# A change to a kernel

A Trainium2 kernel in raw Bass. Each change is traced through the code before it is run; then its result is given, and at the end why.

## The inputs

From the reference program:

~~~python
kernel_name = 'mk_xattn_ffn_d2_seqx_r4_bee8a3'
~~~

The reference program's inputs, by name, type and shape:

~~~text
x: float32 [16, 256, 256]
ctx_1024: float32 [16, 77, 256]
L0_ffn_gate_w: float32 [16, 256]
L0_ffn_gate_b: float32 [16]
L0_ffn_We1: float32 [16, 256, 128]
L0_ffn_be1: float32 [16, 128]
L0_ffn_We2: float32 [16, 128, 256]
L0_ffn_be2: float32 [16, 256]
L0_ffn_We3: float32 [16, 256, 128]
L0_ffn_be3: float32 [16, 128]
L0_ffn_ws1: float32 [256, 256]
L0_ffn_bs1: float32 [256]
L0_ffn_ws2: float32 [256, 256]
L0_ffn_bs2: float32 [256]
L0_ffn_ws3: float32 [256, 256]
L0_ffn_bs3: float32 [256]
L1_xattn_w_sim: float32 [768]
L1_xattn_b_sim: float32 [1]
L1_xattn_W_qv: float32 [1024, 256]
L1_xattn_b_qv: float32 [256]
L1_ffn_centroids: float32 [8, 256]
L1_ffn_ln_g: float32 [8, 256]
L1_ffn_ln_b: float32 [8, 256]
L1_ffn_w1: float32 [8, 1024, 256]
L1_ffn_b1: float32 [8, 1024]
L1_ffn_w2: float32 [8, 256, 1024]
L1_ffn_b2: float32 [8, 256]
~~~

## The kernel

This version passes the check below. Parts that the changes do not touch are left out, as marked.

~~~python
from contextlib import ExitStack
import numpy as np
import concourse.bass as bass
from concourse import mybir
ALU = mybir.AluOpType
ACT = mybir.ActivationFunctionType
AX = mybir.AxisListType
F32 = mybir.dt.float32
I32 = mybir.dt.int32
U32 = mybir.dt.uint32
P = 128
B, S, D = 16, 256, 256
C = 77
TOK = B * S
NT = TOK // P
TPB = S // P
KD = D // P
# ... lines 18 to 27 left out
C_ID, C_TRI, C_ONE, C_IOTA = 0, 128, 256, 384
C_WIDE = C_IOTA + 256
# ... lines 30 to 40 left out
def flat2(ap):
    return ap.rearrange("p a n -> p (a n)")
E0, K0, I0 = 16, 2, 128
GRP = 4
U0 = 4
NTL0 = -(-((TOK * K0 + E0 * (P - 1)) // P) // (2 * U0)) * 2 * U0
# ... lines 47 to 55 stand in the diff
    chain(dve.tensor_reduce(top, v, AX.X, ALU.max))
    chain(dve.tensor_tensor(t3, v, wide(top), ALU.is_ge))
    chain(dve.tensor_tensor(t3, t3, rev.unsqueeze(1).to_broadcast([P, NT, ne]), ALU.mult))
    chain(dve.tensor_reduce(t1, t3, AX.X, ALU.min))
    chain(dve.tensor_tensor(oh, rev.unsqueeze(1).to_broadcast([P, NT, ne]), wide(t1), ALU.is_equal))
def assign_slots(dve, chain, r, ohs, slots, ne, rank_ps, tot_ps, s_mask, s_rank):
    totE, cum, sst, cnt, ti, tl, tend, delta, red = (r[n] for n in (
        "totE", "cum", "sst", "cnt", "ti", "tl", "tend", "delta", "red"))
    t3 = r["t3"]
    if len(ohs) == 2:
        chain(dve.tensor_tensor(r["mask"], ohs[0], ohs[1], ALU.add))
    dve.engine_nop().then_inc(s_mask, 1)
# ... lines 68 to 83 left out
    for oh, slot in zip(ohs, slots):
# ... lines 85 to 87 left out
def assign_tiles(dve, chain, r, etile, ne, ntl, cst):
    cmp, tend = r["cmp"], r["tend"]
    chain(dve.tensor_tensor(cmp, tend[0:1, :].unsqueeze(1).to_broadcast([1, ntl, ne]),
                            cst[0:1, C_IOTA:C_IOTA + ntl].unsqueeze(2).to_broadcast([1, ntl, ne]), ALU.is_le))
    chain(dve.tensor_reduce(r["tsum"], cmp, AX.X, ALU.add))
    chain(dve.tensor_scalar(etile, r["tsum"], float(ne - 1), None, ALU.min))
class Chain:
    def __init__(self, eng, sem, base=0):
        self.eng, self.sem, self.base, self.n = eng, sem, base, 0
    def __call__(self, ins):
        self.n += 1
        ins.then_inc(self.sem, 1)
        self.eng.wait_ge(self.sem, self.base + self.n)
# ... lines 101 to 103 left out
def build(nc, top, a, out):
    def sb(ctx, name, shape, dt=F32):
        return ctx.enter_context(nc.sbuf_tensor(name, shape, dt))
    def pb(ctx, name, shape, dt=F32):
        return ctx.enter_context(nc.psum_tensor(name, shape, dt))
    def sem(name):
        return top.enter_context(nc.semaphore(name))
    cst = sb(top, "cst", [P, C_WIDE])
    ident = cst[:, C_ID:C_ID + P]
    xres = sb(top, "xres", [P, NT, D])
    ctx_all = sb(top, "ctx_sb", [P, B, D])
    ctx_sb = ctx_all[0:C, :, :]
    mv = sb(top, "mv", [P, NT, 2])
    rstd = sb(top, "rstd", [P, NT])
    nmr = sb(top, "nmr", [P, NT])
    st6 = sb(top, "st6", [P, NT, 6])
    lnt = sb(top, "lnt", [P, 3, NT])
    rows_mem = [sb(top, f"rows{g}", [P, 4, D + 2]) for g in range(2)]
    rows = [m[:, :, 0:D] for m in rows_mem]
# ... lines 123 to 126 left out
    def load_stats(dve, load_sems, s_st):
        per = NT // len(load_sems)
        for c in range(len(load_sems)):
            dve.wait_ge(load_sems[c], 16)
            for u in range(per):
                dve.bn_stats(st6[:, c * per + u, :], xres[:, c * per + u, :]).then_inc(s_st, 1)
        dve.wait_ge(s_st, NT)
    def moments(chain, dve):
        even, odd = st6[:, :, 0:3], st6[:, :, 3:6]
        mean, var, half, sq = mv[:, :, 0], mv[:, :, 1], lnt[:, 0, :], lnt[:, 1, :]
# ... lines 137 to 142 left out
    def norm_tile(dve, dst, t):
        return dve.tensor_scalar(dst, flat2(xres[:, bass.ds(t, 1), :]), rstd[:, bass.ds(t, 1)], nmr[:, bass.ds(t, 1)],
                                 ALU.mult, ALU.add)
    def rstd_steps(dve, chain, s_var, s_root):
        ve, t0, t1 = lnt[:, 0, :], lnt[:, 1, :], lnt[:, 2, :]
        dve.tensor_scalar(ve, mv[:, :, 1], EPS, None, ALU.add).then_inc(s_var, 1)
        dve.wait_ge(s_root, 1)
        chain(dve.reciprocal(t1, t0))
        chain(dve.tensor_tensor(t1, ve, t1, ALU.mult))
        chain(dve.tensor_tensor(t1, t1, t0, ALU.add))
        chain(dve.tensor_scalar(t1, t1, 0.5, None, ALU.mult))
        chain(dve.reciprocal(rstd[:, :], t1))
# ... lines 155 to 165 stand in the diff
                sp.dma_start(v[:, c:c + w], zbuf[:, 0:w]).then_inc(s_zero, 16)
    with ExitStack() as warp_sems:
        old_sems = []
        def warp_sem(name):
            old_sems.append(warp_sems.enter_context(nc.semaphore(name)))
# ... lines 171 to 178 left out
def phase_warp(nc, a, k):
    sb, pb, sem = k["sb"], k["pb"], k["warp_sem"]
    cst, ident, xres, rstd, nmr, lnt, st6 = (k[n] for n in ("cst", "ident", "xres", "rstd", "nmr", "lnt", "st6"))
    x_tok, s_cst = k["x_tok"], k["s_cst"]
    with ExitStack() as ctx:
        ctx_sb = k["ctx_sb"]
        DSK = RPL * STEPS * WCOL
        RSK = (RPL + 1) * SKEW
        CH = (LANES - 1) * RPL * S
        arena = sb(ctx, "w_arena", [P, max(DSK + RSK, CH)])
# ... lines 189 to 204 left out
        xn = [k["rows"][u][:, 0:TPB, :] for u in range(2)]
        xT = [sb(ctx, f"w_xT{u}", [P, KD, S]) for u in range(2)]
# ... lines 207 to 219 left out
        x_in = [sem(f"w_x_in{c}") for c in range(4)]
# ... lines 221 to 223 left out
        s_tp, s_xT, s_sq, s_dd, s_d2 = (sem("w_" + n) for n in ("tp", "xT", "sq", "dd", "d2"))
# ... lines 225 to 230 left out
        s_corner, s_st2 = k["sem"]("w_corner"), sem("w_st2")
# ... lines 232 to 234 left out
        def _(sp):
            sp.dma_start(cst[:, :], a["cst"]).then_inc(s_cst, 16)
            for c in range(4):
                sp.dma_start(xres[:, 8 * c:8 * c + 8, :], x_tok[:, 8 * c:8 * c + 8, :]).then_inc(x_in[c], 16)
# ... lines 239 to 379 left out
            def fetch(b, u):
                for i in range(TPB):
                    k["norm_tile"](dve, xn[u][:, i, :], b * TPB + i)
                dve.tensor_copy(path[u][:, :], flat2(ctx_sb[:, bass.ds(b, 1), :])).then_inc(s_ctp, 1)
            def turned(b, u):
                dve.wait_ge(s_tp, b + 1)
                dve.tensor_copy(xT[u][:, :, :], tpx[u][:, :, :]).then_inc(s_xT, 1)
                dve.wait_ge(s_cT, b + 1)
                dve.tensor_copy(cT[u][:, :, :], tpc[u][:, :, 0:C]).then_inc(s_cTs, 1)
# ... lines 389 to 487 left out
    sb, pb, sem = k["sb"], k["pb"], k["sem"]
    cst, ident, xres, rstd, nmr, lnt = (k[n] for n in ("cst", "ident", "xres", "rstd", "nmr", "lnt"))
    xs, ys, rows, slots, wk = (k[n] for n in ("xs0", "ys0", "rows", "slots", "wk"))
    NE, G4 = E0, E0 // GRP
    NG = TOK // 512
# ... lines 493 to 497 left out
        b2 = sb(ctx, "e_b2", [P, NE, D])
# ... lines 499 to 505 left out
        xT = sb(ctx, "e_xT", [P, NG, KD * 512])
# ... lines 507 to 509 left out
        arena = sb(ctx, "e_arena", [P, 3072])
        shared_buf = [sb(ctx, f"e_sh{i}", [P, 1024]) for i in range(2)]
        gsh, ssh = ([buf[:, 512 * i:512 * i + 512] for i in range(KD)] for buf in shared_buf)
        gate_xT = [buf[:, :].rearrange("p (c k n) -> p c k n", c=2, k=KD) for buf in shared_buf]
# ... lines 514 to 517 left out
        yo, sg, gT = expert_buf(2048, 1024), expert_buf(4096, 512), expert_buf(5120, 512)
        big = [arena[:, 512 * i:512 * i + 512].rearrange("p (t e) -> p t e", e=NE) for i in range(6)]
        sr, scb, oh1, oh2, t3, mask = big[0], big[1], big[2], big[3], big[4], big[5]
        score_T = [arena[0:NE, 512 * (1 + u):512 * (2 + u)] for u in range(2)]
        small = sb(ctx, "e_small", [P, 8, NT * G4])
        em = sb(ctx, "e_em", [P, NE])
        mx, t1 = small[:, 0, 0:NT], small[:, 1, 0:NT]
        etile = sb(ctx, "e_etile", [1, NTL0 // U0], I32)
# ... lines 526 to 528 left out
             "cum": scb.rearrange("p t e -> p (t e)").rearrange("p (e t) -> p e t", e=NE), "sst": sb(ctx, "e_sst", [P, NE + 1])[:, :],
             "ti": sb(ctx, "e_ti", [P, NE], I32)[:, :], "red": small[:, 2, 0:NT],
             "cmp": arena[0:1, 0:NTL0 * NE].rearrange("p (t e) -> p t e", e=NE), "tsum": sb(ctx, "e_tsum", [1, NTL0])[:, :],
             "words": sb(ctx, "e_words", [1, NTL0 // U0])[:, :]}
        for i, n in enumerate(("cnt", "tl", "tend", "delta")):
            r[n] = small[:, 3 + i, 0:NE]
        bank = [pb(ctx, f"e_bank{u}", [P, 512]) for u in range(8)]
        w_in = [sem(f"e_w_in{i}") for i in range(5)]
# ... lines 537 to 540 left out
        sct = [sem(f"e_sct{u}") for u in range(8)]
        x_in = [sem(f"e_x_in{g}") for g in range(2)]
# ... lines 543 to 546 left out
        s_sT, s_back = sem("e_sT"), sem("e_back")
# ... lines 548 to 553 left out
        def first_weights(g, u, e, j):
            cols = slice(j * I0, (j + 1) * I0)
            return w13_now[g][:, u, :, cols], flat2b(w13[:, :, bass.ds(e, 1), cols])
# ... lines 557 to 628 left out
            def turned(g, u):
                for c in range(2):
                    act.wait_ge(s_tp, g * 2 + c + 1)
                    act.copy(flat3(xT4[:, bass.ds(g, 1), :, c * 256:(c + 1) * 256]),
                             bank[2 * u + c][:, :].rearrange("p (k n) -> p k n", k=KD)).then_inc(s_xTall, 1)
            def scores_out(g, u):
                act.wait_ge(s_gs, g + 1)
                act.copy(score_T[u], bank[6 + u][0:NE, :]).then_inc(s_sT, 1)
# ... lines 637 to 657 left out
            def turned_in(h, g):
                for u in range(U0):
                    act.wait_ge(s_xt, first(h, g) + u + 1)
                    act.copy(xinT[g][:, u, :, :], bank[4 * g + u][:, 0:D].rearrange("p (k n) -> p k n", k=KD)).then_inc(s_xe, 1)
# ... lines 662 to 702 left out
            def scores(g, u):
                pe.wait_ge(s_xT, g * 2 + 2)
                for kb in range(KD):
                    ins = pe.matmul(bank[6 + u][0:NE, :].rearrange("p (c n) -> p c n", c=2), gw[:, kb, :], gate_xT[u][:, :, kb, :],
                                    start=(kb == 0), stop=(kb == KD - 1))
                ins.then_inc(s_gs, 1)
            def scores_ready(g, fresh=False):
                if not fresh:
                    pe.wait_ge(s_gate, g - 1)
                pe.wait_ge(s_sT, g + 1)
            def turn_scores(g, u):
                for i in range(4):
                    ins = pe.transpose(bank[4 + u][:, i * NE:(i + 1) * NE], score_T[u][:, i * P:(i + 1) * P], ident[0:NE, 0:NE])
                ins.then_inc(s_back, 1)
# ... lines 717 to 789 left out
            def out_rows(h, g):
                es = experts(pe, h, g)
                for u in range(U0):
                    pe.wait_ge(s_g, first(h, g) + u + 1)
                    pe.matmul(bank[4 * g + u][:, 0:D], gT[g][:, u, :], flat2(w2[:, bass.ds(es[u], 1), :]), start=True, stop=True).then_inc(s_yp, 1)
# ... lines 795 to 813 left out
            def normal(g, u):
                for i in range(4):
                    ins = k["norm_tile"](dve, rows[u][:, i, :], g * 4 + i)
                    if i % 2 == 1:
                        ins.then_inc(s_xn, 1)
            def turned(g, u):
                for c in range(2):
                    dve.wait_ge(s_xTall, g * 2 + c + 1)
                    dve.tensor_copy(gate_xT[u][:, c, :, :], flat3(xT4[:, bass.ds(g, 1), :, c * 256:(c + 1) * 256])).then_inc(s_xT, 1)
            def scores(g, u):
                dve.wait_ge(s_back, g + 1)
                dve.tensor_copy(sr[:, bass.ds(g * 4, 4), :], bank[4 + u][:, 0:4 * NE].rearrange("p (t e) -> p t e", e=NE)).then_inc(s_gate, 1)
# ... lines 826 to 887 left out
                k["norm_tile"](dve, stage[t % 8], t).then_inc(s_row, 1)
# ... lines 889 to 919 left out
            chain(dve.tensor_reduce(r["words"], packed, AX.X, ALU.add))
            chain(dve.tensor_copy(etile[:, :], r["words"]))
# ... lines 922 to 931 left out
            def results(h, g, es, fresh=False):
                if not fresh:
                    dve.wait_ge(y_out[g], h * 16)
                for u in range(U0):
                    dve.wait_ge(s_yp, first(h, g) + u + 1)
                    dve.tensor_tensor(yo[g][:, u, :], bank[4 * g + u][:, 0:D], flat2(b2[:, bass.ds(es[u], 1), :]), ALU.add).then_inc(s_yo, 1)
# ... lines 938 to 952 left out
def phase_xattn(nc, a, k):
    sb, sem = k["sb"], k["sem"]
    pb = k["pb"]
    cst, ident, xres, st6, rows, slots, wk = (k[n] for n in ("cst", "ident", "xres", "st6", "rows", "slots", "wk"))
    ones = cst[:, C_ONE:C_ONE + P]
    TPP = 2 * TPB
    with ExitStack() as ctx:
        ctx_sb = k["ctx_sb"]
# ... lines 961 to 974 left out
        xn, hcT, hqT, prT, wp = (four(n, s) for n, s in (("xn", [P, TPB, D]), ("hcT", [P, KD, S]), ("hqT", [P, KD, S]),
                                                         ("prT", [P, KD, S]), ("wp", [P, KD, D])))
        A, Ck, Dk, O = ([pb(ctx, f"a_{n}{u}", [P, 512]) for u in range(2)] for n in "ACDO")
        CT = 2 * P
        w_in = [sem(f"a_w_in{i}") for i in range(2)]
# ... lines 980 to 1064 left out
                def piece(u, i):
                    if before is not None:
                        last(before, 1 - g, u, i, used)
# ... lines 1068 to 1141 left out
        def _(dve):
            CHAIN = 10
            def combine(p):
# ... lines 1145 to 1149 left out
                for u in range(TPP):
                    t = p * TPP + u
                    xt = flat2(xres[:, bass.ds(t, 1), :])
# ... lines 1153 to 1166 left out
                dve.tensor_tensor(ln[:, 4, :], ln[:, 1, :], ln[:, 2, :], ALU.add).then_inc(q["var"], 1)
# ... lines 1168 to 1175 left out
                dve.scalar_tensor_tensor(ln[:, 8, :], ln[:, 0, :], -0.5, ln[:, 7, :], ALU.mult, ALU.mult).then_inc(q["nmr"], 1)
# ... lines 1177 to 1183 left out
            def finish(p, u):
# ... lines 1185 to 1189 left out
                xb = xres[:, bass.ds(b * TPB, TPB), :]
                dve.tensor_tensor(xb, tmp[u][:, :, :], xb, ALU.add).then_inc(q["add"], 1)
            def final_stats(p, u):
                b = p * 2 + u
                for i in range(TPB):
                    dve.bn_stats(flat2(st6[:, bass.ds(b * TPB + i, 1), :]), flat2(xres[:, bass.ds(b * TPB + i, 1), :])).then_inc(q["fst"], 1)
            def half(p, g, before=None, settled=None, more=True):
# ... lines 1197 to 1227 left out
                for u in range(2):
                    b = p * 2 + u
                    dve.wait_ge(q["exp"], b * TPB + TPB)
                    dve.reciprocal(ssum[u][:, TPB:2 * TPB], ssum[u][:, 0:TPB]).then_inc(q["rs"], 1)
# ... lines 1232 to 1235 left out
                for u in range(2):
                    dve.wait_ge(q["erow"], p * 2 + u + 1)
                    dve.reciprocal(esum[u][:, 1:2], esum[u][:, 0:1]).then_inc(q["es"], 1)
# ... lines 1239 to 1245 left out
                if before is not None:
                    dve.wait_ge(q["add"], before * 2 + 1)
# ... lines 1248 to 1262 left out
            dve.wait_ge(w_in[0], 32)
            dve.wait_ge(w_in[1], 32)
            half(0, 0)
            half(1, 1, 0)
            with dve.Fori(1, NH - 1) as h:
# ... lines 1268 to 1270 left out
            half(B // 2 - 1, 1, B // 2 - 2, B // 2 - 3, more=False)
            for p, u in ((B // 2 - 2, 1), (B // 2 - 1, 0), (B // 2 - 1, 1)):
                finish(p, u)
                dve.wait_ge(q["add"], p * 2 + u + 1)
                final_stats(p, u)
# ... lines 1276 to 1414 stand in the diff
                                   scale=flat2(lgb[:, bass.ds(e, 1), kb:kb + 1]), bias=flat2(lgb[:, bass.ds(e, 1), KD + kb:KD + kb + 1])).then_inc(q["xe"], 1)
# ... lines 1416 to 1512 stand in the diff
                    for kb in range(KD):
                        if f == 0:
                            pe.wait_ge(q["xe"], n * KD + kb + 1)
                        ins = pe.matmul(bank[4 * u + f // 4][:, (f % 4) * P:(f % 4 + 1) * P], w1_now[:, kb, f * P:(f + 1) * P], xT[u][:, kb, :],
# ... lines 1517 to 1663 stand in the diff
        return m.reshape(-1, P, m.shape[-1]).transpose(1, 0, 2)
    we = np.concatenate([w["L0_ffn_We1"], w["L0_ffn_We3"]], axis=2)
    return {
        "gate_w": blocks(w["L0_ffn_gate_w"].T),
# ... lines 1668 to 1701 left out
~~~

## The check

Each version is built for the chip and then run in the instruction-level simulator with its race detector on. The run must end, and the outputs must be finite and agree with the reference within bounds. A version can fail by a data race, a semaphore race, a deadlock, NaN or inf, wrong values, a read of memory that it has not written, or a refusal by the build. The simulator fills memory that was never written with NaN and refuses most reads of bytes that still belong to an earlier tile. The race detector takes semaphore waits and drains, with what follows from them, as order. Queue order serves between TensorE's matmuls and transposes, except in the row-tile case below; on another engine it does not order a compute instruction's write after an earlier compute instruction's read, whatever the distance. It also counts as data races, when nothing orders them, two engines on one PSUM bank and 32-partition quadrant, reads included; two matmuls from different row tiles of one tiling mode into one bank and quadrant; and two Pool instructions in which different Q7 cores both read or both write the same 16 partitions, the cores being counted from each operand's start partition. A wait on an engine's compute instruction covers its earlier compute instructions. Most reads of SBUF or PSUM bytes last written under another tensor's name are refused, padding included.

## Change 1, to the kernel above

~~~diff
--- before.py
+++ after.py
@@ -47,9 +47,10 @@
 E1, F1 = 8, 1024
 FB = F1 // P
 U1 = 2
-NTL1 = -(-((TOK + E1 * (P - 1)) // P) // 4) * 4
-IN, BASE, GATE, TOKEN = 0, D, 2 * D, 2 * D + 1
-SLOT1 = 2 * D + 4
+NTL1 = (TOK + E1 * (P - 1)) // P
+SIDE = 8
+IN, BASE = 0, D
+SLOT1 = 2 * D + SIDE
 def pick_first_max(dve, chain, oh, top, v, rev, t3, t1, ne):
     def wide(ap):
         return ap.unsqueeze(2).to_broadcast([P, NT, ne])
@@ -155,11 +156,11 @@
         chain(dve.scalar_tensor_tensor(nmr[:, :], mv[:, :, 0], -1.0, rstd[:, :], ALU.mult, ALU.mult))
     xs0 = nc.dram_tensor("xs0", [NTL0 * P, D], F32).ap()
     ys0 = nc.dram_tensor("ys0", [NTL0 * P, D], F32).ap()
-    xs1 = nc.dram_tensor("xs1", [NTL1 * P, SLOT1], F32).ap()
+    xr1 = nc.dram_tensor("xr1", [TOK, D + SIDE], F32).ap()
     s_zero = sem("s_zero")
-    n_zero = sum(-(-words // 1024) for words in (NTL0 * D, NTL1 * SLOT1))
+    n_zero = sum(-(-words // 1024) for words in (NTL0 * D,))
     def zero_fill(sp, zbuf):
-        for slot_rows in (xs0, xs1):
+        for slot_rows in (xs0,):
             v = slot_rows.rearrange("(p r) d -> p (r d)", p=P)
             for c in range(0, v.shape[1], 1024):
                 w = min(1024, v.shape[1] - c)
@@ -1276,139 +1277,152 @@
 def phase_moe1(nc, a, out, k):
     sb, pb, sem = k["sb"], k["pb"], k["sem"]
     cst, ident, xres, rstd, nmr, lnt, st6, mv, w1 = (k[n] for n in ("cst", "ident", "xres", "rstd", "nmr", "lnt", "st6", "mv", "l1_w1"))
-    xs = k["xs1"]
+    xr_dram = k["xr1"]
     NE = E1
+    NG = NT // 4
+    CHUNK = 8
+    NCH = NT // CHUNK
+    RING = 8
+    AHEAD = 2
     with ExitStack() as ctx:
         w2 = sb(ctx, "f_w2", [P, FB, NE, D])
         b1 = sb(ctx, "f_b1", [P, NE, FB])
         b2 = sb(ctx, "f_b2", [P, NE, D])
         lgb = sb(ctx, "f_lgb", [P, NE, 2 * KD])
         cw = sb(ctx, "f_cw", [P, KD, NE])
-        slot_row = [k["rows_mem"][v // 2][:, :, :].rearrange("p t d -> p (t d)")[:, (v % 2) * SLOT1:(v % 2 + 1) * SLOT1] for v in range(4)]
-        side = sb(ctx, "f_side", [P, NT, SLOT1 - GATE])
+        flat_x = xres[:, :, :].rearrange("p t d -> p (t d)")
+        row = [flat_x[:, v * SLOT1:(v + 1) * SLOT1] for v in range(RING)]
+        side = sb(ctx, "f_side", [P, NT, SIDE])
         number = sb(ctx, "f_number", [P, NT])
         spare = sb(ctx, "f_spare", [P, NTL1])
-        where = sb(ctx, "f_where", [P, 4, 1])
-        tick = sb(ctx, "f_tick", [1, 2])
-        row_out = sb(ctx, "f_row_out", [P, 4], U32)
+        vacant = sb(ctx, "f_vacant", [P, NTL1])
+        holder = sb(ctx, "f_holder", [P, NTL1])
+        row_in = sb(ctx, "f_row_in", [P, NTL1], U32)
+        row_out = sb(ctx, "f_row_out", [P, NTL1], U32)
         xT = [sb(ctx, f"f_xT{u}", [P, KD, P]) for u in range(U1)]
         arena = k["ctx_all"][:, :, :].rearrange("p b d -> p (b d)")
         w1_now = arena[:, 0:KD * F1].rearrange("p (k n) -> p k n", k=KD)
         hT = [arena[:, KD * F1 + F1 * u:KD * F1 + F1 * (u + 1)].rearrange("p (f n) -> p f n", f=FB) for u in range(U1)]
-        big = [arena[:, 256 * i:256 * i + 256].rearrange("p (t e) -> p t e", e=NE) for i in range(5)]
-        aff, oh, t3 = big[0], big[1], big[2]
-        gate_xT = [arena[:, 2048 + 1024 * u:3072 + 1024 * u].rearrange("p (c k n) -> p c k n", c=2, k=KD) for u in range(2)]
-        score_T = [arena[0:NE, 1024 + 512 * u:1536 + 512 * u] for u in range(2)]
+        big = [arena[:, 256 * i:256 * i + 256].rearrange("p (t e) -> p t e", e=NE) for i in range(4)]
+        oh, t3 = big[0], big[1]
+        gate_xT = [arena[:, 2048 + 1024 * u:3072 + 1024 * u].rearrange("p (k n) -> p k n", k=KD) for u in range(2)]
+        lo_hot = [arena[:, 2048 + 1024 * v:3072 + 1024 * v].rearrange("p (j n) -> p j n", n=P) for v in range(2)]
+        hi_hot = [k["rows_mem"][v][:, :, :].rearrange("p t d -> p (t d)")[:, 0:CHUNK * NTL1].rearrange("p (j n) -> p j n", n=NTL1) for v in range(2)]
         em = sb(ctx, "f_em", [P, NE])
         sm = sb(ctx, "f_sm", [P, 8, NT])
         top, t1, alpha = sm[:, 0, :], sm[:, 1, :], sm[:, 2, :]
-        rs2, nm2 = sb(ctx, "f_rs2", [P, NT]), sb(ctx, "f_nm2", [P, NT])
         slot = sb(ctx, "f_slot", [P, NT], U32)
+        lohi_i = sb(ctx, "f_lohi_i", [P, 2, NT], U32)
+        lohi = sb(ctx, "f_lohi", [P, 2, NT])
         etile = sb(ctx, "f_etile", [1, NTL1], I32)
-        r = {"totE": big[3].rearrange("p t e -> p (t e)").rearrange("p (e t) -> p e t", e=NE), "t3": t3,
-             "cum": big[4].rearrange("p t e -> p (t e)").rearrange("p (e t) -> p e t", e=NE), "sst": sb(ctx, "f_sst", [P, NE + 1])[:, :],
+        r = {"totE": big[2].rearrange("p t e -> p (t e)").rearrange("p (e t) -> p e t", e=NE), "t3": t3,
+             "cum": big[3].rearrange("p t e -> p (t e)").rearrange("p (e t) -> p e t", e=NE), "sst": sb(ctx, "f_sst", [P, NE + 1])[:, :],
              "ti": sb(ctx, "f_ti", [P, NE], I32)[:, :], "red": sm[:, 3, :],
              "cmp": sb(ctx, "f_cmp", [1, NTL1, NE])[:, :, :], "tsum": sb(ctx, "f_tsum", [1, NTL1])[:, :]}
         for i, n in enumerate(("cnt", "tl", "tend", "delta")):
             r[n] = sm[:, 4 + i, 0:NE]
         bank = [pb(ctx, f"f_bank{u}", [P, 512]) for u in range(8)]
+        turned_ps, score_ps, index_ps, rank_ps, tot_ps = bank[0:4], bank[4], bank[5], bank[6], bank[7]
         w_in = [sem(f"f_w_in{i}") for i in range(2)]
-        names = ("var root dve xn tp xT gs gate var2 root2 exp1 exp2 mask rank slot row xt xe w1a w1b hh ht1 ht2 yp yb yo where iota tick").split()
+        names = ("var root dve xn tp xT gs var2 root2 exp1 exp2 mask rank slot iota side lohi hot hi used idx row "
+                 "xi xt xe w1a w1b hh ht1 ht2 yp yb yo xr_out xb").split()
         q = {n: sem("f_" + n) for n in names}
-        sct = [sem(f"f_sct{u}") for u in range(4)]
-        x_in = [sem(f"f_x_in{v}") for v in range(4)]
-        s_sT, s_back = sem("f_sT"), sem("f_back")
-        s_out = [sem(f"f_out{v}") for v in range(4)]
+        x_in = [sem(f"f_x_in{v}") for v in range(RING)]
+        s_out = [sem(f"f_out{v}") for v in range(RING)]
         block = ctx.enter_context(nc.Block())
-        ROUNDS = NTL1 // 4
-        def before(h, v):
-            return (h, v - 1) if v else (h - 1, 3)
-        def after(h, v):
-            return (h, v + 1) if v < 3 else (h + 1, 0)
         PIECES = 4
         FPP = FB // PIECES
         ROWS, RES = 2, 3
         def expert(eng, n):
-            return eng.value_load(etile[0:1, bass.ds(n, 1)], min_val=0, max_val=NE - 1)
+            return eng.value_load(etile[0:1, n:n + 1], min_val=0, max_val=NE - 1)
         def piece(e, c):
             cols = slice(c * FPP * P, (c + 1) * FPP * P)
             return w1_now[:, :, cols], flat2b(w1[:, :, bass.ds(e, 1), cols])
+        xr_rows = xr_dram.rearrange("(t p) d -> p t d", p=P)
         @block.sync
         def _(sp):
             sp.dma_start(cw[:, :, :], a["cw"]).then_inc(w_in[0], 16)
+            for c in range(4):
+                sp.dma_start(xr_rows[:, 8 * c:8 * c + 8, 0:D], xres[:, 8 * c:8 * c + 8, :]).then_inc(q["xr_out"], 16)
             for dst, name in ((b1[:, :, :], "b1"), (lgb[:, :, :], "lgb")):
                 sp.dma_start(dst, a[name]).then_inc(w_in[1], 16)
             sp.dma_start(b2[:, :, :].rearrange("p e n -> p (e n)"), a["L1_ffn_b2"].rearrange("e n -> (e n)").partition_broadcast(P)).then_inc(w_in[1], 16)
             for c in range(4):
                 sp.dma_start(w2[:, 2 * c:2 * c + 2, :, :], a["l1_w2"][:, 2 * c:2 * c + 2, :, :]).then_inc(w_in[1], 16)
-            for u in range(4):
-                sp.wait_ge(sct[u], 16 * NT // 4)
-            for v in range(4):
-                sp.dma_start(slot_row[v], xs[v * P:(v + 1) * P, :]).then_inc(x_in[v], 16)
-            with sp.Fori(1, ROUNDS) as h:
-                for v in range(4):
-                    sp.wait_ge(s_out[v], h * 16)
-                    sp.dma_start(slot_row[v], xs[bass.ds((h * 4 + v) * P, P), :]).then_inc(x_in[v], 16)
         @block.gpsimd
         def _(pool):
-            pool.memset(tick[:, :], 0.0).then_inc(q["iota"], 1)
             pool.iota(number[:, :], pattern=[[P, NT]], base=1, channel_multiplier=1,
                       allow_small_or_imprecise_dtypes=True).then_inc(q["iota"], 1)
             pool.iota(spare[:, :], pattern=[[P, NTL1]], base=TOK + 1, channel_multiplier=1,
                       allow_small_or_imprecise_dtypes=True).then_inc(q["iota"], 1)
-            pool.wait_ge(q["slot"], 1)
-            for t in range(NT):
-                pool.wait_ge(q["row"], t + 1)
-                pool.indirect_dma_start(out=xs, out_offset=bass.IndirectOffsetOnAxis(ap=slot[:, t:t + 1], axis=0),
-                                        in_=slot_row[t % 4], in_offset=None).then_inc(sct[t % 4], 16)
+            pool.wait_ge(q["iota"], 2)
+            pool.wait_ge(q["lohi"], 1)
+            for c in range(NCH):
+                if c >= 2:
+                    pool.wait_ge(q["used"], c - 1)
+                for j in range(CHUNK):
+                    t = c * CHUNK + j
+                    ins = pool.tensor_scalar(hi_hot[c % 2][:, j, :], cst[:, C_IOTA:C_IOTA + NTL1], lohi[:, 1, t:t + 1], number[:, t:t + 1],
+                                             ALU.is_equal, ALU.mult)
+                ins.then_inc(q["hi"], 1)
+            def fetch(n):
+                if n >= RING:
+                    pool.wait_ge(s_out[n % RING], 16 * (n // RING))
+                pool.indirect_dma_start(out=row[n % RING][:, BASE:SLOT1], out_offset=None, in_=xr_dram,
+                                        in_offset=bass.IndirectOffsetOnAxis(ap=row_in[:, n:n + 1], axis=0)).then_inc(x_in[n % RING], 16)
+            def first_weights(n):
+                e = expert(pool, n)
+                for c in range(PIECES // 2):
+                    if n:
+                        pool.wait_ge(q["hh"], (n - 1) * PIECES + c + 1)
+                    pool.tensor_copy(*piece(e, c)).then_inc(q["w1a"], 1)
+            def send(n):
+                pool.wait_ge(q["yo"], n + 1)
+                pool.indirect_dma_start(out=out, out_offset=bass.IndirectOffsetOnAxis(ap=row_out[:, n:n + 1], axis=0),
+                                        in_=row[n % RING][:, BASE:BASE + D], in_offset=None).then_inc(s_out[n % RING], 16)
+            pool.wait_ge(q["idx"], 1)
+            pool.wait_ge(q["xr_out"], 16 * 5)
+            for n in range(2):
+                fetch(n)
             pool.wait_ge(q["slot"], 2)
             pool.wait_ge(k["s_w1"], 16 * E1)
-            def first_weights(n, fresh=False):
-                e = expert(pool, n)
-                for c in range(PIECES // 2):
-                    if not fresh:
-                        pool.wait_ge(q["hh"], (n - 1) * PIECES + c + 1)
-                    pool.tensor_copy(*piece(e, c)).then_inc(q["w1a"], 1)
-            def send(h, v, fresh=False):
-                n = h * 4 + v
-                pool.wait_ge(q["yo"], n + 1)
-                if not fresh:
-                    pool.wait_ge(q["tick"], n)
-                pool.tensor_tensor(tick[:, 1:2], tick[:, 0:1], tick[:, 0:1], ALU.add).then_inc(q["tick"], 1)
-                pool.indirect_dma_start(out=out, out_offset=bass.IndirectOffsetOnAxis(ap=row_out[:, v:v + 1], axis=0),
-                                        in_=slot_row[v][:, BASE:BASE + D], in_offset=None).then_inc(s_out[v], 16)
-            first_weights(0, fresh=True)
-            first_weights(1)
-            for v in range(2):
-                first_weights(v + 2)
-                send(0, v, fresh=(v == 0))
-            with pool.Fori(1, ROUNDS) as h:
-                for v in range(4):
-                    first_weights(h * 4 + v)
-                    send(*before(*before(h, v)))
-            send(ROUNDS - 1, 2)
-            send(ROUNDS - 1, 3)
-            for v in range(4):
-                pool.wait_ge(s_out[v], 16 * ROUNDS)
+            first_weights(0)
+            for n in range(2, RING - 2):
+                fetch(n)
+            pool.wait_ge(q["row"], 1)
+            for n in range(NTL1):
+                if n + 1 < NTL1:
+                    first_weights(n + 1)
+                if n >= 1:
+                    send(n - 1)
+                if n + RING - 2 < NTL1:
+                    fetch(n + RING - 2)
+            send(NTL1 - 1)
+            for v in range(RING):
+                pool.wait_ge(s_out[v], 16 * len(range(v, NTL1, RING)))
         @block.scalar
         def _(act):
             act.wait_ge(q["var"], 1)
             act.activation(lnt[:, 1, :], lnt[:, 0, :], ACT.Sqrt).then_inc(q["root"], 1)
-            act.wait_ge(q["var2"], 1)
-            act.activation(lnt[:, 1, :], lnt[:, 0, :], ACT.Sqrt).then_inc(q["root2"], 1)
-            def scores_out(g, u):
-                act.wait_ge(q["gs"], g + 1)
-                act.copy(score_T[u], bank[6 + u][0:NE, :]).then_inc(s_sT, 1)
-            with act.Fori(0, NT // 8) as h:
-                scores_out(h * 2, 0)
-                scores_out(h * 2 + 1, 1)
+            for g in range(NG):
+                if g == 2:
+                    act.wait_ge(q["var2"], 1)
+                    act.activation(lnt[:, 1, :], lnt[:, 0, :], ACT.Sqrt).then_inc(q["root2"], 1)
+                for c in range(2):
+                    act.wait_ge(q["tp"], g * 2 + c + 1)
+                    if g >= 2:
+                        act.wait_ge(q["gs"], g - 1)
+                    act.copy(gate_xT[g % 2][:, :, c * 256:(c + 1) * 256],
+                             turned_ps[2 * (g % 2) + c][:, :].rearrange("p (k n) -> p k n", k=KD)).then_inc(q["xT"], 1)
             act.wait_ge(q["exp1"], 1)
             act.activation(alpha, top, ACT.Exp, scale=-1.0).then_inc(q["exp2"], 1)
+            act.wait_ge(q["side"], 1)
+            act.dma_start(xr_rows[:, :, D:D + SIDE], side[:, :, :]).then_inc(q["xr_out"], 16)
             act.wait_ge(w_in[1], 16 * 7)
             act.wait_ge(q["slot"], 2)
             act.wait_ge(k["s_w1"], 16 * E1)
-            def turned_in(h, v, e):
-                n, u = h * 4 + v, v % 2
+            def turned_in(n, e):
+                u = n % 2
                 act.wait_ge(q["xt"], n + 1)
                 for kb in range(KD):
                     act.activation(xT[u][:, kb, :], bank[4 * u + ROWS][:, kb * P:(kb + 1) * P], ACT.Identity,
@@ -1416,97 +1430,76 @@
             def second_weights(e):
                 for c in range(PIECES // 2, PIECES):
                     act.copy(*piece(e, c)).then_inc(q["w1b"], 1)
-            def rectified(v, e):
-                u = v % 2
+            def rectified(n, e):
+                u = n % 2
                 for f in range(FB // 2, FB):
                     act.activation(hT[u][:, f, :], bank[4 * u + 1][:, (f - 4) * P:(f - 3) * P], ACT.Relu,
                                    bias=flat2(b1[:, bass.ds(e, 1), f:f + 1])).then_inc(q["ht2"], 1)
-            def tile(h, v, e, last=False):
+            e = expert(act, 0)
+            second_weights(e)
+            turned_in(0, e)
+            for n in range(NTL1):
+                last = n + 1 == NTL1
                 if not last:
-                    h_next, v_next = after(h, v)
-                    e_next = expert(act, h_next * 4 + v_next)
-                    turned_in(h_next, v_next, e_next)
-                act.wait_ge(q["hh"], (h * 4 + v + 1) * PIECES)
+                    e_next = expert(act, n + 1)
+                    turned_in(n + 1, e_next)
+                act.wait_ge(q["hh"], (n + 1) * PIECES)
                 if not last:
                     second_weights(e_next)
-                rectified(v, e)
-                return None if last else e_next
-            e = expert(act, 0)
-            second_weights(e)
-            turned_in(0, 0, e)
-            for v in range(4):
-                e = tile(0, v, e)
-            with act.Fori(1, ROUNDS - 1) as h:
-                e = expert(act, h * 4)
-                for v in range(4):
-                    e = tile(h, v, e)
-            e = expert(act, NTL1 - 4)
-            for v in range(4):
-                e = tile(ROUNDS - 1, v, e, last=(v == 3))
+                if n >= 2:
+                    act.wait_ge(q["yp"], n - 1)
+                rectified(n, e)
+                e = e_next
         @block.tensor
         def _(pe):
             pe.wait_ge(w_in[0], 16)
-            def turn(g, u, fresh=False, turned_later=None, fresh_scores=False):
+            def turn(g):
                 for c in range(2):
-                    if c == 1 and turned_later is not None:
-                        scores_ready(turned_later, fresh_scores)
-                    if not fresh:
-                        pe.wait_ge(q["xT"], g * 2 + c - 3)
                     pe.wait_ge(q["xn"], g * 2 + c + 1)
+                    if g >= 2:
+                        pe.wait_ge(q["xT"], (g - 2) * 2 + c + 1)
                     for i in range(2):
                         for kb in range(KD):
-                            ins = pe.transpose(bank[2 * u + c][:, kb * 256 + i * P:kb * 256 + (i + 1) * P],
-                                               k["rows"][u][:, 2 * c + i, kb * P:(kb + 1) * P], ident)
+                            ins = pe.transpose(turned_ps[2 * (g % 2) + c][:, kb * 256 + i * P:kb * 256 + (i + 1) * P],
+                                               k["rows"][g % 2][:, 2 * c + i, kb * P:(kb + 1) * P], ident)
                     ins.then_inc(q["tp"], 1)
-            def scores(g, u):
-                pe.wait_ge(q["xT"], g * 2 + 2)
-                for kb in range(KD):
-                    ins = pe.matmul(bank[6 + u][0:NE, :].rearrange("p (c n) -> p c n", c=2), cw[:, kb, :], gate_xT[u][:, :, kb, :],
-                                    start=(kb == 0), stop=(kb == KD - 1))
+            def scores(g):
+                for i in range(4):
+                    t = 4 * g + i
+                    if i % 2 == 0:
+                        pe.wait_ge(q["xT"], g * 2 + i // 2 + 1)
+                    for kb in range(KD):
+                        ins = pe.matmul(score_ps[:, t * NE:(t + 1) * NE], gate_xT[g % 2][:, kb, i * P:(i + 1) * P], cw[:, kb, :],
+                                        start=(kb == 0), stop=(kb == KD - 1))
                 ins.then_inc(q["gs"], 1)
-            def scores_ready(g, fresh=False):
-                if not fresh:
-                    pe.wait_ge(q["gate"], g - 1)
-                pe.wait_ge(s_sT, g + 1)
-            def turn_scores(g, u):
-                for i in range(4):
-                    ins = pe.transpose(bank[4 + u][:, i * NE:(i + 1) * NE], score_T[u][:, i * P:(i + 1) * P], ident[0:NE, 0:NE])
-                ins.then_inc(s_back, 1)
-            turn(0, 0, fresh=True)
-            turn(1, 1, fresh=True)
-            scores(0, 0)
-            turn(2, 0, turned_later=0, fresh_scores=True)
-            turn_scores(0, 0)
-            scores(1, 1)
-            turn(3, 1, turned_later=1, fresh_scores=True)
-            turn_scores(1, 1)
-            scores(2, 0)
-            with pe.Fori(2, NT // 8) as h:
-                turn(h * 2, 0, turned_later=h * 2 - 2)
-                turn_scores(h * 2 - 2, 0)
-                scores(h * 2 - 1, 1)
-                turn(h * 2 + 1, 1, turned_later=h * 2 - 1)
-                turn_scores(h * 2 - 1, 1)
-                scores(h * 2, 0)
-            scores_ready(NT // 4 - 2)
-            turn_scores(NT // 4 - 2, 0)
-            scores(NT // 4 - 1, 1)
-            scores_ready(NT // 4 - 1)
-            turn_scores(NT // 4 - 1, 1)
+            turn(0)
+            for g in range(1, NG):
+                turn(g)
+                scores(g - 1)
+            scores(NG - 1)
             pe.wait_ge(q["mask"], 1)
-            pe.matmul(bank[6][:, 0:NT * NE], cst[:, C_TRI:C_TRI + P], oh.rearrange("p t e -> p (t e)"), start=True, stop=True)
-            pe.matmul(bank[7][:, 0:NT * NE], cst[:, C_ONE:C_ONE + P], oh.rearrange("p t e -> p (t e)"), start=True, stop=True).then_inc(q["rank"], 1)
+            pe.matmul(rank_ps[:, 0:NT * NE], cst[:, C_TRI:C_TRI + P], oh.rearrange("p t e -> p (t e)"), start=True, stop=True)
+            pe.matmul(tot_ps[:, 0:NT * NE], cst[:, C_ONE:C_ONE + P], oh.rearrange("p t e -> p (t e)"), start=True, stop=True).then_inc(q["rank"], 1)
+            for c in range(NCH):
+                pe.wait_ge(q["hot"], c + 1)
+                pe.wait_ge(q["hi"], c + 1)
+                for j in range(CHUNK):
+                    ins = pe.matmul(index_ps[:, 0:NTL1], lo_hot[c % 2][:, j, :], hi_hot[c % 2][:, j, :],
+                                    start=(c == 0 and j == 0), stop=(c == NCH - 1 and j == CHUNK - 1))
+                ins.then_inc(q["used"], 1)
             pe.wait_ge(q["slot"], 2)
             pe.wait_ge(k["s_w1"], 16 * E1)
             pe.wait_ge(w_in[1], 16 * 7)
-            def turn_in(h, v):
-                u = v % 2
-                pe.wait_ge(x_in[v], h * 16 + 16)
+            def turn_in(n):
+                u = n % 2
+                pe.wait_ge(q["xi"], n + 1)
+                if n >= 2:
+                    pe.wait_ge(q["xe"], (n - 1) * KD)
                 for kb in range(KD):
-                    ins = pe.transpose(bank[4 * u + ROWS][:, kb * P:(kb + 1) * P], slot_row[v][:, IN + kb * P:IN + (kb + 1) * P], ident)
+                    ins = pe.transpose(bank[4 * u + ROWS][:, kb * P:(kb + 1) * P], row[n % RING][:, IN + kb * P:IN + (kb + 1) * P], ident)
                 ins.then_inc(q["xt"], 1)
-            def inner(h, v):
-                n, u = h * 4 + v, v % 2
+            def inner(n):
+                u = n % 2
                 for f in range(FB):
                     if f % FPP == 0:
                         pe.wait_ge(q["w1a" if f < FB // 2 else "w1b"], n * (PIECES // 2) + f % (FB // 2) // FPP + 1)
@@ -1517,147 +1510,126 @@
                                         start=(kb == 0), stop=(kb == KD - 1))
                     if f % FPP == FPP - 1:
                         ins.then_inc(q["hh"], 1)
-            def out_rows(h, v, fresh=False):
-                n, u = h * 4 + v, v % 2
+            def out_rows(n):
+                u = n % 2
                 e = expert(pe, n)
-                if not fresh:
+                if n >= 2:
                     pe.wait_ge(q["yb"], n - 1)
                 pe.wait_ge(q["ht1"], (n + 1) * (FB // 2))
                 pe.wait_ge(q["ht2"], (n + 1) * (FB // 2))
                 for f in range(FB):
                     ins = pe.matmul(bank[4 * u + RES][:, 0:D], hT[u][:, f, :], flat2(flat2b(w2[:, f:f + 1, bass.ds(e, 1), :])), start=(f == 0), stop=(f == FB - 1))
                 ins.then_inc(q["yp"], 1)
-            turn_in(0, 0)
-            inner(0, 0)
-            turn_in(0, 1)
-            for v in range(1, 4):
-                inner(0, v)
-                turn_in(*after(0, v))
-                out_rows(0, v - 1, fresh=(v <= 2))
-            with pe.Fori(1, ROUNDS - 1) as h:
-                for v in range(4):
-                    inner(h, v)
-                    turn_in(*after(h, v))
-                    out_rows(*before(h, v))
-            for v in range(4):
-                inner(ROUNDS - 1, v)
-                if v < 3:
-                    turn_in(ROUNDS - 1, v + 1)
-                out_rows(*before(ROUNDS - 1, v))
-            out_rows(ROUNDS - 1, 3)
+            turn_in(0)
+            for n in range(NTL1):
+                inner(n)
+                if n + 1 < NTL1:
+                    turn_in(n + 1)
+                if n:
+                    out_rows(n - 1)
+            out_rows(NTL1 - 1)
         @block.vector
         def _(dve):
             chain = Chain(dve, q["dve"])
             k["moments"](chain, dve)
             k["rstd_steps"](dve, chain, q["var"], q["root"])
-            dve.wait_ge(w_in[0], 16)
-            def normal(g, u):
+            rs2, nm2, rs1, nm1, gate = (side[:, :, i] for i in range(5))
+            def normal(g):
+                if g >= 2:
+                    dve.wait_ge(q["tp"], 2 * (g - 1))
                 for i in range(4):
-                    ins = k["norm_tile"](dve, k["rows"][u][:, i, :], g * 4 + i)
+                    ins = k["norm_tile"](dve, k["rows"][g % 2][:, i, :], g * 4 + i)
                     if i % 2 == 1:
                         ins.then_inc(q["xn"], 1)
-            def turned(g, u):
-                for c in range(2):
-                    dve.wait_ge(q["tp"], g * 2 + c + 1)
-                    dve.tensor_copy(gate_xT[u][:, c, :, :], bank[2 * u + c][:, :].rearrange("p (k n) -> p k n", k=KD)).then_inc(q["xT"], 1)
-            def scores(g, u):
-                dve.wait_ge(s_back, g + 1)
-                dve.tensor_copy(aff[:, bass.ds(g * 4, 4), :], bank[4 + u][:, 0:4 * NE].rearrange("p (t e) -> p t e", e=NE)).then_inc(q["gate"], 1)
-            normal(0, 0)
-            normal(1, 1)
+            normal(0)
+            normal(1)
             ve, t0, tt, mean2 = lnt[:, 0, :], lnt[:, 1, :], lnt[:, 2, :], sm[:, 3, :]
             chain(dve.tensor_tensor(ve, mv[:, :, 1], rstd[:, :], ALU.mult))
             chain(dve.tensor_tensor(ve, ve, rstd[:, :], ALU.mult))
             dve.tensor_scalar(ve, ve, EPS, None, ALU.add).then_inc(q["var2"], 1)
+            chain(dve.memset(side[:, :, 5:], 0.0))
             chain(dve.tensor_tensor(mean2, mv[:, :, 0], rstd[:, :], ALU.mult))
             chain(dve.tensor_tensor(mean2, mean2, nmr[:, :], ALU.add))
+            for g in range(2, NG):
+                normal(g)
             dve.wait_ge(q["root2"], 1)
             chain(dve.reciprocal(tt, t0))
             chain(dve.tensor_tensor(tt, ve, tt, ALU.mult))
             chain(dve.tensor_tensor(tt, tt, t0, ALU.add))
             chain(dve.tensor_scalar(tt, tt, 0.5, None, ALU.mult))
             chain(dve.reciprocal(t0, tt))
-            chain(dve.tensor_tensor(rs2[:, :], rstd[:, :], t0, ALU.mult))
+            chain(dve.tensor_tensor(rs2, rstd[:, :], t0, ALU.mult))
             chain(dve.tensor_tensor(tt, nmr[:, :], mean2, ALU.subtract))
-            chain(dve.tensor_tensor(nm2[:, :], tt, t0, ALU.mult))
-            turned(0, 0)
-            normal(2, 0)
-            turned(1, 1)
-            normal(3, 1)
-            with dve.Fori(1, NT // 8 - 1) as h:
-                turned(h * 2, 0)
-                normal(h * 2 + 2, 0)
-                scores(h * 2 - 2, 0)
-                turned(h * 2 + 1, 1)
-                normal(h * 2 + 3, 1)
-                scores(h * 2 - 1, 1)
-            turned(NT // 4 - 2, 0)
-            scores(NT // 4 - 4, 0)
-            turned(NT // 4 - 1, 1)
-            scores(NT // 4 - 3, 1)
-            scores(NT // 4 - 2, 0)
-            scores(NT // 4 - 1, 1)
-            dve.wait_ge(q["gate"], NT // 4)
-            chain(dve.tensor_scalar(rstd[:, :], rstd[:, :], 1.0, None, ALU.add))
+            chain(dve.tensor_tensor(nm2, tt, t0, ALU.mult))
+            chain(dve.tensor_scalar(rs1, rstd[:, :], 1.0, None, ALU.add))
+            chain(dve.tensor_copy(nm1, nmr[:, :]))
             chain(dve.tensor_scalar(em[:, :], cst[:, C_IOTA:C_IOTA + NE], float(-NE), None, ALU.add))
-            pick_first_max(dve, chain, oh, top, aff, em[:, :], t3, t1, NE)
+            dve.wait_ge(q["gs"], NG)
+            score3 = score_ps[:, 0:NT * NE].rearrange("p (t e) -> p t e", e=NE)
+            pick_first_max(dve, chain, oh, top, score3, em[:, :], t3, t1, NE)
             dve.engine_nop().then_inc(q["exp1"], 1)
-            assign_slots(dve, chain, r, (oh,), [slot[:, :]], NE,
-                         bank[6][:, 0:NT * NE].rearrange("p (t e) -> p t e", e=NE), bank[7][:, 0:NT * NE].rearrange("p (t e) -> p t e", e=NE),
-                         q["mask"], q["rank"])
-            dve.engine_nop().then_inc(q["slot"], 1)
+            dve.engine_nop().then_inc(q["mask"], 1)
             dve.wait_ge(q["exp2"], 1)
             chain(dve.tensor_scalar(alpha, alpha, 1.0, None, ALU.add))
-            chain(dve.memset(side[:, :, 2:], 0.0))
-            chain(dve.reciprocal(side[:, :, 0], alpha))
-            dve.wait_ge(q["iota"], 3)
-            chain(dve.tensor_copy(side[:, :, 1], number[:, :]))
-            for t in range(NT):
-                if t >= 4:
-                    dve.wait_ge(sct[t % 4], 16 * (t // 4))
-                row = slot_row[t % 4]
-                dve.tensor_scalar(row[:, IN:IN + D], xres[:, t, :], rs2[:, t:t + 1], nm2[:, t:t + 1], ALU.mult, ALU.add)
-                dve.tensor_scalar(row[:, BASE:BASE + D], xres[:, t, :], rstd[:, t:t + 1], nmr[:, t:t + 1], ALU.mult, ALU.add)
-                dve.tensor_copy(row[:, GATE:], side[:, t, :]).then_inc(q["row"], 1)
-                if t == 4:
-                    assign_tiles(dve, chain, r, etile[:, :], NE, NTL1, cst)
-                    dve.engine_nop().then_inc(q["slot"], 1)
-            dve.wait_ge(w_in[1], 16 * 7)
-            def rectified(h, v, e):
-                n, u = h * 4 + v, v % 2
+            chain(dve.reciprocal(gate, alpha))
+            dve.engine_nop().then_inc(q["side"], 1)
+            assign_slots(dve, chain, r, (oh,), [slot[:, :]], NE,
+                         rank_ps[:, 0:NT * NE].rearrange("p (t e) -> p t e", e=NE), tot_ps[:, 0:NT * NE].rearrange("p (t e) -> p t e", e=NE),
+                         q["slot"], q["rank"])
+            chain(dve.tensor_scalar(lohi_i[:, 0, :], slot[:, :], P - 1, None, ALU.bitwise_and))
+            chain(dve.tensor_scalar(lohi_i[:, 1, :], slot[:, :], 7, None, ALU.logical_shift_right))
+            chain(dve.tensor_copy(lohi[:, :, :], lohi_i[:, :, :]))
+            dve.engine_nop().then_inc(q["lohi"], 1)
+            for c in range(NCH):
+                if c >= 2:
+                    dve.wait_ge(q["used"], c - 1)
+                dve.tensor_tensor(lo_hot[c % 2], lohi[:, 0, c * CHUNK:(c + 1) * CHUNK].unsqueeze(2).to_broadcast([P, CHUNK, P]),
+                                  cst[:, C_IOTA:C_IOTA + P].unsqueeze(1).to_broadcast([P, CHUNK, P]), ALU.is_equal).then_inc(q["hot"], 1)
+            assign_tiles(dve, chain, r, etile[:, :], NE, NTL1, cst)
+            dve.engine_nop().then_inc(q["slot"], 1)
+            dve.wait_ge(q["iota"], 2)
+            dve.wait_ge(q["used"], NCH)
+            holders = index_ps[:, 0:NTL1]
+            dve.tensor_scalar(row_in[:, :], holders, -1.0, 0.0, ALU.add, ALU.max).then_inc(q["idx"], 1)
+            chain(dve.tensor_copy(holder[:, :], holders))
+            chain(dve.scalar_tensor_tensor(vacant[:, :], holder[:, :], 0.0, spare[:, :], ALU.is_equal, ALU.mult))
+            chain(dve.scalar_tensor_tensor(row_out[:, :], holder[:, :], -1.0, vacant[:, :], ALU.add, ALU.add))
+            dve.engine_nop().then_inc(q["row"], 1)
+            def rows_in(n):
+                m = row[n % RING]
+                dve.wait_ge(x_in[n % RING], 16 * (n // RING + 1))
+                s = [m[:, 2 * D + i:2 * D + i + 1] for i in range(5)]
+                dve.tensor_scalar(m[:, IN:IN + D], m[:, BASE:BASE + D], s[0], s[1], ALU.mult, ALU.add).then_inc(q["xi"], 1)
+                dve.tensor_scalar(m[:, BASE:BASE + D], m[:, BASE:BASE + D], s[2], s[3], ALU.mult, ALU.add).then_inc(q["xb"], 1)
+            def rectified(n, e):
+                u = n % 2
                 dve.wait_ge(q["hh"], n * PIECES + PIECES // 2)
+                if n >= 2:
+                    dve.wait_ge(q["yp"], n - 1)
                 for f in range(FB // 2):
                     dve.tensor_scalar(hT[u][:, f, :], bank[4 * u][:, f * P:(f + 1) * P], flat2(b1[:, bass.ds(e, 1), f:f + 1]), 0.0,
                                       ALU.add, ALU.max).then_inc(q["ht1"], 1)
-            def results(h, v, e):
-                n, u, row = h * 4 + v, v % 2, slot_row[v]
-                dve.wait_ge(x_in[v], h * 16 + 16)
-                dve.scalar_tensor_tensor(where[:, v, :], row[:, TOKEN:TOKEN + 1], 0.0, spare[:, bass.ds(n, 1)],
-                                         ALU.is_equal, ALU.mult).then_inc(q["where"], 1)
+            def results(n, e):
+                u, m = n % 2, row[n % RING]
+                dve.wait_ge(q["xt"], n + 1)
                 dve.wait_ge(q["yp"], n + 1)
-                dve.tensor_tensor(row[:, IN:IN + D], bank[4 * u + RES][:, 0:D], flat2(b2[:, bass.ds(e, 1), :]), ALU.add).then_inc(q["yb"], 1)
-                dve.wait_ge(q["where"], 3 * n + 1)
-                dve.scalar_tensor_tensor(where[:, v, :], row[:, TOKEN:TOKEN + 1], -1.0, where[:, v, :],
-                                         ALU.add, ALU.add).then_inc(q["where"], 1)
-                dve.wait_ge(q["where"], 3 * n + 2)
-                dve.tensor_copy(row_out[:, v:v + 1], where[:, v, :]).then_inc(q["where"], 1)
+                dve.tensor_tensor(m[:, IN:IN + D], bank[4 * u + RES][:, 0:D], flat2(b2[:, bass.ds(e, 1), :]), ALU.add).then_inc(q["yb"], 1)
+                dve.wait_ge(q["xb"], n + 1)
                 dve.wait_ge(q["yb"], n + 1)
-                dve.scalar_tensor_tensor(row[:, BASE:BASE + D], row[:, IN:IN + D], row[:, GATE:GATE + 1], row[:, BASE:BASE + D],
+                dve.scalar_tensor_tensor(m[:, BASE:BASE + D], m[:, IN:IN + D], m[:, 2 * D + 4:2 * D + 5], m[:, BASE:BASE + D],
                                          ALU.mult, ALU.add).then_inc(q["yo"], 1)
-            def tile(h, v, e_before):
-                e = expert(dve, h * 4 + v)
-                rectified(h, v, e)
-                results(*before(h, v), e_before)
-                return e
-            e = expert(dve, 0)
-            rectified(0, 0, e)
-            for v in range(1, 4):
-                e = tile(0, v, e)
-            with dve.Fori(1, ROUNDS) as h:
-                e = expert(dve, h * 4 - 1)
-                for v in range(4):
-                    e = tile(h, v, e)
-            results(ROUNDS - 1, 3, expert(dve, NTL1 - 1))
+            for n in range(AHEAD):
+                rows_in(n)
+            dve.wait_ge(w_in[1], 16 * 7)
+            e = None
+            for n in range(NTL1):
+                if n + AHEAD < NTL1:
+                    rows_in(n + AHEAD)
+                before, e = e, expert(dve, n)
+                rectified(n, e)
+                if n:
+                    results(n - 1, before)
+            results(NTL1 - 1, e)
 def lay_out(inputs):
     w = {n: np.asarray(v) for n, v in inputs.items()}
     def blocks(m):
~~~

### Trace

1. The diff in order, without judgement.
 - Constants: `NTL1` is now (4096 + 8·127)//128 = 39 (was 40). `SIDE = 8`, `SLOT1 = 2 * D + SIDE` = 520.
 - `xs1` gives way to DRAM `xr1` [4096, 264]; `zero_fill` and `n_zero` cover `xs0` only.
 - Buffers: `row` is eight 520-word views of `xres`; `side` has 8 columns; `vacant`, `holder`, `row_in`, `lohi_i`, `lohi` are new; `lo_hot` lies on `gate_xT`'s bytes, `hi_hot` on `rows_mem`; `score_ps` is bank 4, `index_ps` 5, `rank_ps` 6, `tot_ps` 7.
 - SP writes `xres` to `xr1`; Pool builds `hi_hot`, then gathers, copies weights and scatters, unrolled over 39 tiles.
 - ACT evacuates transposes and sends `side`; PE scores directly and builds an index by matmul.
 - DVE makes statistics, one-hots, index, `rows_in`, `rectified`, `results`.

2. Sizes. The worst tile count is floor(5112/128) = 39, so 39 suffices. `row` ends at 8·520 = 4160 of 8192 words. `hi_hot` needs 8·39 = 312 of 1032 words per buffer. `lo_hot` is 2 × 1024 at 2048, the same span as `hT`; `w1_now` holds 0 to 2048, over `big`. All stay inside their tensors and keep one tensor name.

3. Gating front. Does the double buffer close? `turn(2)` waits `xT >= 1`, then 2; `normal(2)` waits `tp >= 2`; ACT at g=2 waits `gs >= 1`, and `scores(0)` precedes `turn(2)` on PE. At g=7: `tp >= 12`, `xT >= 11` and 12, `gs >= 6`. `var2` is raised before `normal(2)`, so ACT's Sqrt at g=2 does not block. No cycle. Scores sit at 8 columns per token tile in bank 4, each accumulation pair finished before the next `start`. A later start clears bits, not data, as the Trainium skill's PSUM page states. DVE reads bank 4 only after `gs >= 8`.

4. Slots. `assign_slots` receives `q["slot"]` as its mask semaphore: would that let waiters through early? It gives 1; the nop after `assign_tiles` gives 2, and all three engines wait for 2. PE's rank matmul waits the separate `mask`. `side` is complete before `side` is raised: columns 0 to 4 by chained ops, 5 to 7 by the memset.

5. Index. `lo_hot` and `hi_hot` chunk c ≥ 2 wait `used >= c - 1`; at c=2 that is chunk 0, at c=3 chunk 1. The 32 matmuls form one group in bank 5, and each slot gets at most one token number (fp32, ≤ 4096). DVE reads bank 5 after `used >= 4`. These reads come after `slot` reaches 2; could `inner(1)` overwrite bank 5 (4·1 + 4//4) meanwhile? `turn_in(0)` first waits `xi >= 1`, and `rows_in(0)` follows the index reads on DVE. Closed. The old bytes of `rows_mem` and `gate_xT` were last read by PE before `gs` reached 8, which DVE waits for, and `lohi` passes this to Pool.

6. Gather. `xr_out` reaches 80 only with four SP transfers and ACT's one, so `pool.wait_ge(q["xr_out"], 16 * 5)` covers every byte of `xr1` and the DMA reads of `xres`. `idx` follows every `norm_tile` read. `row_in` clamps vacant slots to row 0, which is written. `fetch(8)` at n=2 waits `s_out[0] >= 16`, after `send(0)` at n=1; the last, `fetch(38)` at n=32, uses ring 6 and waits 64, met by sends 6, 14, 22, 30. The final waits are 80 for v < 7 and 64 for v = 7: 7·5 + 4 = 39.

7. Tile loop on PE. `inner(2)` writes banks 0 and 1 without its own wait for `ht1` or `ht2`. `out_rows(0)` in trip 1 came before it and waited `ht1 >= 4` and `ht2 >= 4`, closing the readers of tile 0. `turn_in(2)` waits `xe >= 2`; `out_rows(2)` waits `yb >= 1`; `rectified(2)` on both engines waits `yp >= 1`. For n=38 the values are `xe >= 74`, `yb >= 37`, `yp >= 37`, each naming tile 36. `xT[u]` is rewritten after `xt >= n + 1`, and `turn_in(n)` follows `inner(n - 1)` on PE. No conflict.

8. Weights. Pool's piece c for n waits `hh >= (n - 1) * 4 + c + 1`; ACT's second half for n+1 waits `(n + 1) * 4`. Each is the last read of that piece. The first writes over `big` follow `slot >= 2`.

9. `rows_in(n)` on DVE. It waits `x_in[n % RING]`: 16 at n=0, 48 at n=16, 80 at n=38 (ring 6). Two instructions follow:
 `dve.tensor_scalar(m[:, IN:IN + D], m[:, BASE:BASE + D], s[0], s[1], ALU.mult, ALU.add).then_inc(q["xi"], 1)`
 `dve.tensor_scalar(m[:, BASE:BASE + D], m[:, BASE:BASE + D], s[2], s[3], ALU.mult, ALU.add).then_inc(q["xb"], 1)`
 The first reads words 256 to 511 of the row; the second writes them. What orders that write after the earlier read? No DVE wait stands between them. The first raises `xi`, which only PE waits for, in `turn_in`. Under the check, queue order off TensorE does not order a write after an earlier read. The Trainium skill's Vector engine page calls the per-op DRAIN a start-to-start gap, not a visibility fence. The pair is open for every n, from tile 0. The deleted code wrote IN and BASE into a row buffer while reading `xres`, a separate tensor, so it had no such pair.

10. Does another wait close it indirectly? The second op follows immediately in program order, and its prerequisites are only those before the pair, `x_in` among them. `results` waits `xb >= n + 1` and `xt >= n + 1`, but after the write. Nothing closes it.

11. `results`. `yb` overwrites IN after `xt >= n + 1`, which covers PE's reads and, through `xi`, the first write. `yo` waits `xb` and `yb` on DVE itself. `rows_in(n + 8)` rewrites IN after a chain from `yo` through `send`, `s_out`, `fetch` and `x_in`. These are ordered.

12. Build. Static `value_load`s now run to 39 on each of several engines, and this phase has 53 semaphores against 45. Register and semaphore totals depend on left-out lines, so no refusal can be shown. How `k` obtains `xr1` is left out as well.

13. Weighing. Steps 2 to 8 and 11 close with named waits, and no deadlock or unwritten read appears. The fault of steps 9 and 10 is present on every schedule: DVE rewrites `m[:, BASE:BASE + D]` in place directly after another DVE instruction that reads it, unordered. The values may well come out right, but the race detector should report it at tile 0. The lesser risk is a build refusal over register or semaphore supply. The forecast is a data race.

Verdict before the run: it fails with a data race (chance of passing: 9 in 100).

### Result

The version passed the check. It also gave the right result on a Trainium2 chip.

## Why change 1 passed

A near version failed with a data race:

~~~text
RaceCondition: Single-core race (core 0)
WRITE(ctx_sb) without proper synchronization with prior op READ(ctx_sb) which is PE instruction #1755, but this WRITE is only synchronized with PE instructions through #1750.
Prior Instruction I-12060 :  PE Matmult out=[dt.float32@f_bank5_set:[[512, 128], [1, 39]]] in=[dt.float32@ctx_sb_set+3228:[[4096, 128], [1, 39]], dt.float32@ctx_sb_set+1536:[[4096, 128], [1, 128]]] start_tensor_calc=False stop_tensor_calc=False tile_size=(128, 128) tile_position=(0, 0) 
[cut]
~~~

From that version to this one:

~~~diff
--- before.py
+++ after.py
@@ -1306,8 +1306,7 @@
         big = [arena[:, 256 * i:256 * i + 256].rearrange("p (t e) -> p t e", e=NE) for i in range(4)]
         oh, t3 = big[0], big[1]
-        gate_xT = [arena[:, 1024 + 1024 * u:2048 + 1024 * u].rearrange("p (k n) -> p k n", k=KD) for u in range(2)]
-        lo_hot = [arena[:, 1024 + 1024 * v:2048 + 1024 * v].rearrange("p (j n) -> p j n", n=P) for v in range(2)]
-        hi_hot = arena[:, 3072:3072 + NT * NTL1 // 2].rearrange("p (j n) -> p j n", n=NTL1)
-        hi_hot = [hi_hot[:, v * CHUNK:(v + 1) * CHUNK, :] for v in range(2)]
+        gate_xT = [arena[:, 2048 + 1024 * u:3072 + 1024 * u].rearrange("p (k n) -> p k n", k=KD) for u in range(2)]
+        lo_hot = [arena[:, 2048 + 1024 * v:3072 + 1024 * v].rearrange("p (j n) -> p j n", n=P) for v in range(2)]
+        hi_hot = [k["rows_mem"][v][:, :, :].rearrange("p t d -> p (t d)")[:, 0:CHUNK * NTL1].rearrange("p (j n) -> p j n", n=NTL1) for v in range(2)]
         em = sb(ctx, "f_em", [P, NE])
         sm = sb(ctx, "f_sm", [P, 8, NT])
~~~

The riskiest place is the reuse of `ctx_sb`. `second_weights(0)` on ACT follows `act.wait_ge(q["slot"], 2)`. DVE raises that value after its chunk 3 wait `used >= 2`, not after `used >= 4`, so PE may still be reading chunks 2 and 3.

The near message fits this. Offset 1536 is 1024 + 4·128, and 3228 is 3072 + 4·39: matmul j=4 of an even chunk. If #1750 ends chunk 1, then #1755 is j=4 of chunk 2. The write is not named, but likely it is ACT's first piece, columns 512 to 767, whose k=1 half starts at word 1536. Pool is covered, since it waits `idx`, raised after `used >= NCH`.

This version starts both views at `2048 + 1024 * v`, clear of `w1_now` (0 to 2047), and puts `hi_hot` in `rows_mem`. The remaining overlap, `hT` on `lo_hot`, is ordered: DVE has waited `q["used"], NCH`, and ACT's `rectified(0)` waits `hh`, raised by later PE matmuls. The deciding rule, from the code and the message, is that a buffer's new writer must wait for its last PE reader, or use other bytes.

The trace in hindsight. Steps 9 and 10 went wrong. They took the back-to-back pair ending in `dve.tensor_scalar(m[:, BASE:BASE + D], m[:, BASE:BASE + D], s[2], s[3], ...)` as a certain report. No printed wait separates the pair, and the stated check, read literally, supports a race; the run did not report it. Why the detector accepts it is not shown. Step 13 carried the error into the verdict by calling the fault present on every schedule.

For the chip, step 9 misused the Vector engine page. Its warning concerns reading what an earlier op wrote; here a later op overwrites what an earlier one read. The same page says the pipeline is flushed between ops, though a next op that is not held starts earlier, so it does not by itself prove a hazard. The chip's result was right.

Step 8 closed the weight writes with `slot >= 2` for `big` only. It never asked whether that value covers the index matmuls; it does not. Step 2 had the spans that make them disjoint. Step 2 also noted `hT` over `lo_hot`, and no later step ordered it. The counts in steps 8, 9 and 12 recount correctly.

To carry over. When a change lays matmul operands over a buffer that later holds weights, check for each later writer which PE reads its semaphore really covers, or that the word ranges are disjoint. For PE's reads, a semaphore raised by a third engine carries only the waits that engine had made by then.
